# A change to a kernel

A Trainium2 kernel in raw Bass. Each change is traced through the code before it is run; then its result is given, and at the end why.

## The inputs

From the reference program:

~~~python
kernel_name = 'mk_adj_preln_d1_adj_r2_1bcdfb'
_drawn_inputs = setup_inputs
def setup_inputs(seed: int=0):
    np.random.seed(seed)
    _w = jnp.asarray
    def _rec_inputs():
        import jax
        import jax.numpy as jnp
        _gk = jax.random.key(seed)
        x = 7.22e-05 + 1 * jax.random.normal(jax.random.fold_in(_gk, 1), (64, 128, 1024), jnp.float32)
        _a = jax.random.bernoulli(jax.random.fold_in(_gk, 2), 0.015625, (128, 128))
        _a = jnp.logical_or(_a, jnp.swapaxes(_a, -1, -2))
        _a = jnp.logical_or(_a, jnp.eye(128, dtype=bool))
        _af = _a.astype(jnp.float32)
        _af = _af * jax.random.uniform(jax.random.fold_in(_gk, 3), (128, 128), jnp.float32, 0.05, 0.27663)
        adj = _af
        return (x, adj)
    x, adj = _rec_inputs()
    def _L0_gnn_setup():
        import jax, jax.numpy as jnp
        import numpy as np
        N, B, T = (1024, 16, 128)
        key = jax.random.key(seed)
        k1, k2, k3, k4 = jax.random.split(key, 4)
        x = jax.random.normal(k1, (B, T, N), dtype=jnp.float32)
        weight = jax.random.normal(k2, (T, T), dtype=jnp.float32) * (1.0 / np.sqrt(T))
        bias = jax.random.normal(k3, (T,), dtype=jnp.float32) * 0.01
        u = jax.random.uniform(k4, (N * N, 2), dtype=jnp.float32, minval=1e-06, maxval=1.0 - 1e-06)
        gumbel = -jnp.log(-jnp.log(u))
        return {'x': x, 'weight': weight, 'bias': bias, 'gumbel': gumbel}
    _L0_gnn_all = _L0_gnn_setup()
    _L0_gnn_in = {k: v for k, v in _L0_gnn_all.items() if k in ('bias', 'gumbel')}
    del _L0_gnn_all
    return {'x': x, 'adj': adj, 'L0_gnn_bias': _L0_gnn_in['bias'], 'L0_gnn_gumbel': _L0_gnn_in['gumbel']}
def setup_inputs(seed=0):
    import zlib
    import numpy as np
    out = dict(_drawn_inputs(seed))
    spreads = {}
    factors = {'L0_gnn_bias': 6.086, 'L0_gnn_gumbel': 8.0}
    for name, (base, spread) in spreads.items():
        noise = np.random.default_rng([zlib.crc32(name.encode()), seed]).standard_normal(out[name].shape)
        drawn = base * np.exp(spread * noise) if base else spread * noise
        out[name] = jnp.asarray(drawn.astype(out[name].dtype))
    for name, factor in factors.items():
        out[name] = (out[name] * factor).astype(out[name].dtype)
    return out
~~~

## The kernel

This version passes the check below. Parts that the changes do not touch are left out, as marked.

~~~python
from contextlib import ExitStack
import concourse.bass as bass
from concourse import mybir
def bass_preln_graph_layer(
    nc: bass.Bass,
    x: bass.AP,
    adj: bass.AP,
    bias: bass.AP,
    gumbel: bass.AP,
    out: bass.AP,
):
    fp32 = mybir.dt.float32
    fp16 = mybir.dt.float16
    int32 = mybir.dt.int32
# ... lines 15 to 17 left out
    B, T, N = x.shape
    P = 128
    NB = N // P
    HALF = 512
    GROUPS = B // 4
    STREAMED = 3
# ... lines 24 to 30 stand in the diff
        return g if k == STREAMED else GROUPS + STREAMED * g + k
    gumbel_block = gumbel.rearrange("(i p j) c -> i p (j c)", p=P, j=N)
    ctx = ExitStack()
    with ctx:
        def sb(name, shape, dt=fp32):
            return ctx.enter_context(nc.sbuf_tensor(name, shape, dt))
        def sem(name):
            return ctx.enter_context(nc.semaphore(name))
        cache = sb("cache", [P, GROUPS * 2 * N], fp16)
        xw_u = sb("xw_u", [P, STREAMED, 2, N], fp16)
        xring = sb("xring", [P, 8, N])
        region_a = sb("region_a", [P, 8, N])
        hring = sb("hring", [P, STREAMED, N])
        adj_m = sb("adj_m", [P, NB, N], fp16)
        nm_m = sb("nm_m", [P, NB, N], fp16)
        gout = sb("gout", [P, 4, N])
        rs_row = sb("rs_row", [P, N])
        adj_f = adj_m[:, :, :].rearrange("p a n -> p (a n)").bitcast(fp32)
        nm_f = nm_m[:, :, :].rearrange("p a n -> p (a n)").bitcast(fp32)
        b_hi, b_lo = nm_m, adj_m
        a_m = region_a
        x1 = [xring[:, s, :] for s in range(8)] + [region_a[:, s, :] for s in range(8)]
        h1 = [hring[:, s, :] for s in range(3)] + [adj_f[:, s * N:(s + 1) * N] for s in range(4)] + [nm_f[:, 0:N]]
        pool_sum = nm_f[:, N:2 * N]
        goutf = gout[:, :, :].rearrange("p a n -> p (a n)")
        gum = [goutf[:, 0:2 * N], goutf[:, 2 * N:4 * N], nm_f[:, 2 * N:4 * N], nm_f[:, 0:2 * N]]
        sim_h = [region_a[:, s, :] for s in (0, 1)]
        one_m = [region_a[:, s, :] for s in (2, 3)]
        score0 = [region_a[:, s, :] for s in (4, 5)]
        score1 = [region_a[:, s, :] for s in (6, 7)]
# ... lines 61 to 72 stand in the diff
        bias_c = sb("bias_c", [P, 1])
        l1 = sb("l1", [P, 1])
        w_pow = sb("w_pow", [P, 1])
        w_up = sb("w_up", [P, 1])
        w_back = sb("w_back", [P, 1])
        stats = sb("stats", [P, 2, 4, 2, 6])
        mv = sb("mv", [P, 2, 4, 2])
        ve4 = sb("ve4", [P, 2, 4])
        sd = sb("sd", [P, 2, 4])
        y0 = sb("y0", [P, 2, 4])
        nt = sb("nt", [P, 2, 4])
        rstd = sb("rstd", [P, 2, 4])
        nmr = sb("nmr", [P, 2, 4])
        threes = sb("threes", [P, 4])
        zeros = sb("zeros", [P, 4])
        wait_pad = sb("wait_pad", [P, 1])
        col_v = sb("col_v", [P, NB])
        col_s = sb("col_s", [P, NB])
        col_y = sb("col_y", [P, NB])
# ... lines 92 to 109 stand in the diff
        w_turned = sem("w_turned")
        w_scaled = sem("w_scaled")
        w_back_turned = sem("w_back_turned")
        w_ready = sem("w_ready")
        x_loaded = [sem(f"x_loaded{s}") for s in range(16)]
# ... lines 115 to 117 left out
        stats_made = sem("stats_made")
        mv_made = sem("mv_made")
        ve_made = sem("ve_made")
# ... lines 121 to 123 left out
        h_made = sem("h_made")
        h_used = sem("h_used")
        pool_added = sem("pool_added")
        xw_done = sem("xw_done")
        hi_made = sem("hi_made")
        lo_made = sem("lo_made")
        xsum_made = sem("xsum_made")
# ... lines 131 to 134 left out
        diagn_made = sem("diagn_made")
        rnrow_done = sem("rnrow_done")
        xnrm_made = sem("xnrm_made")
# ... lines 138 to 144 left out
        nm_even = sem("nm_even")
        nm_odd = sem("nm_odd")
        common_done = sem("common_done")
        sq_common = sem("sq_common")
        more_than_one = sem("more_than_one")
        a_made = sem("a_made")
        deg_done = sem("deg_done")
        degv_made = sem("degv_made")
# ... lines 153 to 163 stand in the diff
        bhi_made = sem("bhi_made")
        blo_dve = sem("blo_dve")
        blo_pool = sem("blo_pool")
        p_stats = sem("p_stats")
        p_mv = sem("p_mv")
        p_ve = sem("p_ve")
        p_sd = sem("p_sd")
# ... lines 171 to 176 stand in the diff
        main_done = sem("main_done")
        scaled = sem("scaled")
        out_made = sem("out_made")
        out_stored = [sem(f"out_stored{s}") for s in range(4)]
        block = ctx.enter_context(nc.Block())
        def cached_xw(g, part):
            at = (g * 2 + part) * N
            return cache[:, bass.ds(at, N)]
        @block.sync
        def _(sp):
            def load_x(slot, g, k):
                sp.dma_start(x1[slot], x[entry(g, k), :, :]).then_inc(x_loaded[slot], 16)
            def load_gumbel(i):
                sp.dma_start(gum[i % 4], gumbel_block[i, :, :]).then_inc(g_loaded[i % 4], 16)
            load_x(0, 0, 0)
            load_x(1, 0, 1)
            sp.dma_start(w_in, adj).then_inc(w_loaded, 16)
            for s in range(2, 16):
                load_x(s, s // 4, s % 4)
            sp.dma_start(bias_c[:, :], bias.rearrange("(p a) -> p a", a=1)).then_inc(bias_loaded, 16)
            with sp.Fori(1, GROUPS // 4) as it:
                for s in range(16):
                    sp.wait_ge(h_made, it * 16 + (s - 15))
                    load_x(s, it * 4 + s // 4, s % 4)
            for i in range(3):
                load_gumbel(i)
            for s in range(STREAMED):
                sp.wait_ge(h_made, 4 * GROUPS - 15 + s)
            sp.wait_ge(xsum_made, 1)
            load_gumbel(3)
            for i in range(4, NB):
                sp.wait_ge(adj_made, i - 3)
# ... lines 209 to 216 stand in the diff
                sp.wait_ge(out_made, 4 * g + (k + 1))
                sp.dma_start(out[entry(g, k), :, :], gout[:, k, :]).then_inc(out_stored[k], 16)
            with sp.Fori(0, GROUPS // 2 - 1) as it:
                for s in range(8):
                    store(it * 2 + s // 4, s % 4)
                    load_x(s, it * 2 + (s // 4 + 2), s % 4)
            for s in range(8):
                store(GROUPS - 2 + s // 4, s % 4)
            for k in range(4):
                sp.wait_ge(out_stored[k], 16 * GROUPS)
        @block.gpsimd
        def _(pool):
            step = [0]
            def link(ins):
                step[0] += 1
                ins.then_inc(pool_step, 1)
                pool.wait_ge(pool_step, step[0])
            link(nc.gpsimd.memset(ident[:, :], 0.0))
# ... lines 235 to 240 stand in the diff
            nc.gpsimd.memset(pool_sum, 0.0).then_inc(pool_added, 1)
            def newton(q, kk, y_ready, count, signal, base):
                pool.wait_ge(y_ready, count)
                y, v, t, r, m = y0[:, q, 0:kk], ve4[:, q, 0:kk], nt[:, q, 0:kk], rstd[:, q, 0:kk], nmr[:, q, 0:kk]
                nc.gpsimd.tensor_tensor(t, y, y, ALU.mult).then_inc(pool_step, 1)
                pool.wait_ge(pool_step, base + 1)
                nc.gpsimd.tensor_tensor(t, t, v, ALU.mult).then_inc(pool_step, 1)
                pool.wait_ge(pool_step, base + 2)
                nc.gpsimd.tensor_tensor(t, threes[:, 0:kk], t, ALU.subtract).then_inc(pool_step, 1)
                pool.wait_ge(pool_step, base + 3)
                nc.gpsimd.tensor_tensor(r, y, t, ALU.mult).then_inc(pool_step, 1)
                pool.wait_ge(pool_step, base + 4)
                nc.gpsimd.tensor_tensor(m, mv[:, q, 0:kk, 0], r, ALU.mult).then_inc(pool_step, 1)
# ... lines 254 to 267 stand in the diff
                if i >= 2:
                    pool.wait_ge(adj_made, i - 1)
                nc.gpsimd.tensor_tensor(score1[i % 2], one_m[i % 2], gum[i % 4][:, 1:2 * N:2],
# ... lines 271 to 281 stand in the diff
                                        ALU.subtract).then_inc(blo_pool, 1)
            with pool.Fori(1, GROUPS) as g:
                newton(0, STREAMED, p_y0, g + 1, p_rstd, g * 5 + base2)
# ... lines 285 to 292 stand in the diff
                act.wait_ge(xw_done, g + 1)
                nc.scalar.activation(cached_xw(g, 0), xwp[u], ACT.Copy).then_inc(hi_made, 1)
            act.wait_ge(ve_made, 1)
            root(0, 4, sd_made)
            def pass1(it, first, last):
                for u in range(4):
                    g = it * 4 + u
                    act.wait_ge(rstd_made, g + 1)
                    for k in range(4):
                        if not (first and u < 2):
# ... lines 303 to 309 stand in the diff
                        root((u + 1) % 2, 4, sd_made)
                    if not (first and u == 0):
                        hi_cached(g - 1, (u + 1) % 2)
            pass1(0, True, False)
            with act.Fori(1, GROUPS // 4 - 1) as it:
                pass1(it, False, False)
            pass1(GROUPS // 4 - 1, False, True)
            hi_cached(GROUPS - 1, 1)
            act.wait_ge(xsum_made, 1)
            nc.scalar.activation(x_sq, x_sum, ACT.Square).then_inc(sq_made, 1)
            act.wait_ge(normv_made, 1)
            nc.scalar.activation(col_s[:, :], col_v[:, :], ACT.Sqrt).then_inc(norms_made, 1)
            for i in range(NB):
# ... lines 323 to 325 left out
                nc.scalar.activation(sim_h[i % 2], big[i % 2], ACT.Copy, scale=0.5, bias=0.5).then_inc(simh_made, 1)
                act.wait_ge(simh_made, i + 1)
                if i >= 2:
                    act.wait_ge(score1_made, i - 1)
# ... lines 330 to 355 stand in the diff
            hi_streamed(1, 1)
            hi_streamed(2, 2)
            def pass2(it, us):
                for u in us:
                    g = it * 2 + u
                    act.wait_ge(p_ve, g + 2)
                    root(0, STREAMED, p_sd)
# ... lines 363 to 369 stand in the diff
            with act.Fori(0, GROUPS // 2 - 1) as it:
                pass2(it, (0, 1))
            pass2(GROUPS // 2 - 1, (0,))
        @block.vector
        def _(dve):
            step = [0]
            def link(ins):
                step[0] += 1
                ins.then_inc(dve_step, 1)
                dve.wait_ge(dve_step, step[0])
# ... lines 380 to 397 stand in the diff
            link(nc.vector.tensor_scalar(w_pow[:, :].bitcast(int32), l1[:, :].bitcast(int32), EXPONENT, None,
                                         ALU.bitwise_and))
            link(nc.vector.reciprocal(w_up[:, :], w_pow[:, :]))
            link(nc.vector.tensor_scalar(w_up[:, :], w_up[:, :], W_TOP, None, ALU.mult))
# ... lines 402 to 414 stand in the diff
                    more = not (last and u == 3)
                    nxt = (it, u + 1) if u < 3 else (it + 1, 0)
                    if more:
                        tile_moments(*nxt, 0)
                    dve.wait_ge(sd_made, g + 1)
                    nc.vector.reciprocal(y0[:, u % 2, :], sd[:, u % 2, :]).then_inc(y0_made, 1)
# ... lines 421 to 435 stand in the diff
            def refine(v, y):
                link(nc.vector.tensor_tensor(col_t[:, :], y, y, ALU.mult))
                link(nc.vector.tensor_tensor(col_t[:, :], col_t[:, :], v, ALU.mult))
                link(nc.vector.tensor_scalar(col_t[:, :], col_t[:, :], -0.5, 1.5, ALU.mult, ALU.add))
                link(nc.vector.tensor_tensor(y, y, col_t[:, :], ALU.mult))
            dve.wait_ge(norm_done, 1)
            nc.vector.tensor_copy(col_v[:, :], norm_ps).then_inc(normv_made, 1)
            dve.wait_ge(norms_made, 1)
            link(nc.vector.tensor_scalar(col_y[:, :], col_s[:, :], TINY, None, ALU.max))
            link(nc.vector.reciprocal(rnorm[:, :], col_y[:, :]))
            dve.wait_ge(normv_made, 1)
# ... lines 447 to 458 stand in the diff
                if i >= 2:
                    dve.wait_ge(adj_made, i - 1)
                nc.vector.tensor_tensor(score0[i % 2], sim_h[i % 2], gum[i % 4][:, 0:2 * N:2],
                                        ALU.add).then_inc(score0_made, 1)
            make_score0(0)
            for i in range(NB):
                if i + 1 < NB:
                    make_score0(i + 1)
                dve.wait_ge(score1_made, i + 1)
                dve.wait_ge(score0_made, i + 1)
# ... lines 469 to 490 stand in the diff
            link(nc.vector.tensor_scalar(col_y[:, :], col_s[:, :], TINY, None, ALU.max))
            link(nc.vector.reciprocal(dinv[:, :], col_y[:, :]))
            dve.wait_ge(degv_made, 1)
            refine(col_v[:, :], dinv[:, :])
            nc.vector.scalar_tensor_tensor(out=dinv[:, :], in0=col_v[:, :], scalar=0.0, in1=dinv[:, :],
# ... lines 496 to 517 stand in the diff
                scale_block(i)
                if i + 1 < NB:
                    scale_block(i + 1)
                dve.wait_ge(bhi_made, i + 1)
# ... lines 522 to 527 stand in the diff
                g, k = it * 2 + s // 4, s % 4
                dve.wait_ge(main_done, g * 4 + (k + 1))
                if not (first and s < 4):
                    dve.wait_ge(out_stored[k], g * 16)
                nc.vector.scalar_tensor_tensor(out=gout[:, k, :], in0=big[k % 2], scalar=w_back[:, 0:1],
                                               in1=rs_row[:, :], op0=ALU.mult, op1=ALU.mult).then_inc(scaled, 1)
                dve.wait_ge(x_loaded[s], it * 16 + (LOADS1 + 16))
                dve.wait_ge(scaled, g * 4 + (k + 1))
                nc.vector.scalar_tensor_tensor(out=gout[:, k, :], in0=gout[:, k, :], scalar=bias_c[:, 0:1],
                                               in1=x1[s], op0=ALU.add, op1=ALU.add).then_inc(out_made, 1)
            def pass2(it, first, last):
                for u in range(2):
                    g = it * 2 + u
                    more = not (last and u == 1)
                    if more:
# ... lines 543 to 553 stand in the diff
                            lo_streamed(g * 3 + (k + 2), k - 1)
            pass2(0, True, False)
            with dve.Fori(1, GROUPS // 2 - 1) as it:
                pass2(it, False, False)
            pass2(GROUPS // 2 - 1, False, True)
        @block.tensor
        def _(pe):
            pe.wait_ge(consts, 2)
            pe.wait_ge(w_loaded, 16)
            nc.tensor.transpose(wt_ps, w_in, ident[:, :]).then_inc(w_turned, 1)
            pe.wait_ge(w_scaled, 1)
            nc.tensor.transpose(ws_ps, w_t, ident[:, :]).then_inc(w_back_turned, 1)
            pe.wait_ge(w_ready, 1)
            def make_xw(dst, h_tile, signal):
                for j in range(NB):
                    mm = nc.tensor.matmul(dst[:, j * P:(j + 1) * P], h_tile[:, j * P:(j + 1) * P], w_s[:, :],
                                          start=True, stop=True)
                mm.then_inc(signal, 1)
            def pass1(it, first, last):
                for u in range(4):
                    g = it * 4 + u
# ... lines 575 to 589 stand in the diff
            pass1(GROUPS // 4 - 1, False, True)
            def spread(dst, diag, ready, signal):
                pe.wait_ge(ready, 1)
                for j in range(NB):
# ... lines 594 to 606 stand in the diff
                    pe.wait_ge(simh_made, i - 1)
                for c in range(0, N, HALF):
                    mm = nc.tensor.matmul(big[i % 2][:, c:c + HALF], x_nrm[:, i * P:(i + 1) * P],
                                          x_nrm[:, c:c + HALF], start=True, stop=True)
# ... lines 611 to 620 stand in the diff
                for j in range(NB):
                    nc.tensor.matmul(dst[:, j * P:(j + 1) * P], adj_m[:, j, i * P:(i + 1) * P], ident16[:, :],
                                     start=False, stop=False, skip_group_check=True)
# ... lines 624 to 640 stand in the diff
                mm.then_inc(common_done, 1)
# ... lines 642 to 664 stand in the diff
                    if first:
                        pe.wait_ge(bhi_made, j + 1)
                        pe.wait_ge(blo_dve if j % 2 else blo_pool, j // 2 + 1)
                    for xw, parts in ((hi, (b_hi, b_lo)), (lo, (b_hi,))):
                        for part in parts:
                            for c in range(0, N, HALF):
                                mm = nc.tensor.matmul(dst[:, c:c + HALF], xw[:, j * P:(j + 1) * P],
                                                      part[:, j, c:c + HALF],
                                                      start=(j == 0 and xw is hi and part is b_hi),
                                                      stop=(j == NB - 1 and xw is lo))
                mm.then_inc(main_done, 1)
            def pass2(it, first, last):
                for u in range(2):
                    g = it * 2 + u
# ... lines 679 to 685 stand in the diff
                            pe.wait_ge(p_lo, g * 3 + (k + 1))
                            node_product(g, k, xw_u[:, k, 0, :], xw_u[:, k, 1, :], opening and k == 0)
                        else:
# ... lines 689 to 691 left out
                        if k >= 1 and not (last and u == 1):
                            xw_streamed(g * 3 + (k + 2), k - 1)
            pass2(0, True, False)
            with pe.Fori(1, GROUPS // 2 - 1) as it:
                pass2(it, False, False)
            pass2(GROUPS // 2 - 1, False, True)
# ... lines 698 to 717 left out
~~~

## The check

Each version is built for the chip and then run in the instruction-level simulator with its race detector on. The run must end, and the outputs must be finite and agree with the reference within bounds. A version can fail by a data race, a semaphore race, a deadlock, NaN or inf, wrong values, a read of memory that it has not written, or a refusal by the build. The simulator fills memory that was never written with NaN and refuses most reads of bytes that still belong to an earlier tile.

## Change 1, to the kernel above

~~~diff
--- before.py
+++ after.py
@@ -24,7 +24,10 @@
     LN_EPS = 1e-5
     NORM_EPS = 1e-12
     W_TOP = 2.0 ** 9
-    B_TOP = 2.0 ** 14
+    H_UP = 2.0 ** 10
+    B_UP = 2.0 ** 12
+    C_DOWN = 1.0 / 8
+    A_ONE = C_DOWN ** 2
     TINY = 1e-18
     EXPONENT = 0x7F800000
     def entry(g, k):
@@ -61,12 +64,23 @@
         x_sum = xring[:, 4, :]
         x_nrm = xring[:, 5, :]
         x_sq = xring[:, 6, :]
-        diag_c = xring[:, 7, :]
-        diag_r = xring[:, 6, :]
-        c_row = xring[:, 4, :]
+        diag_n = xring[:, 7, :]
+        xring_f = xring[:, :, :].rearrange("p a n -> p (a n)")
+        a_hi = adj_m
+        a_lo = xring_f[:, 4 * N:8 * N].bitcast(fp16).rearrange("p (a n) -> p a n", n=N)
+        h32_first = [gout[:, k + 1, :] for k in range(STREAMED)]
+        h32_later = [region_a[:, k, :] for k in range(STREAMED)]
+        h16 = [hring[:, k, :].bitcast(fp16).rearrange("p (a n) -> p a n", n=N) for k in range(STREAMED)]
+        c_row = gout[:, 0, :]
+        diag_d = gout[:, 1, :]
+        s_row = gout[:, 2, :]
+        pow_row = gout[:, 2, :]
+        dinv_b = gout[:, 3, 0:HALF].bitcast(fp16).rearrange("p (a n) -> p a n", n=P)
         w_in = gout[:, 3, 0:P]
         w_t = gout[:, 3, P:2 * P]
         w_s = sb("w_s", [P, P])
+        w16 = sb("w16", [P, 2, P], fp16)
+        ones16 = sb("ones16", [P, 2], fp16)
         ident = sb("ident", [P, P])
         ident16 = sb("ident16", [P, P], fp16)
         ones = sb("ones", [P, P])
@@ -92,18 +106,16 @@
         col_t = sb("col_t", [P, NB])
         rnorm = sb("rnorm", [P, NB])
         dinv = sb("dinv", [P, NB])
-        s_col = sb("s_col", [P, NB])
-        c_col = sb("c_col", [P, NB])
-        r_col = sb("r_col", [P, NB])
+        dinv_up = sb("dinv_up", [P, NB])
         psum = ctx.enter_context(nc.psum_tensor("psum", [P, 8 * HALF], fp32))
         big = [psum[:, 0:N], psum[:, N:2 * N]]
         xwp = [psum[:, 2 * N:3 * N], psum[:, 3 * N:4 * N]]
         sum_ps = big[0]
         wt_ps = big[1][:, 0:P]
         ws_ps = big[1][:, HALF:HALF + P]
-        norm_ps = xwp[0][:, 0:NB]
+        norm_ps = big[1][:, 0:NB]
         deg_ps = xwp[0][:, 0:NB]
-        s_ps = xwp[0][:, HALF:HALF + NB]
+        sym_ps = big + xwp
         consts = sem("consts")
         w_loaded = sem("w_loaded")
         bias_loaded = sem("bias_loaded")
@@ -153,11 +165,13 @@
         degs_made = sem("degs_made")
         dinv_made = sem("dinv_made")
         s_done = sem("s_done")
-        diagc_made = sem("diagc_made")
-        diagr_made = sem("diagr_made")
-        rcol_made = sem("rcol_made")
-        crow_done = sem("crow_done")
-        rrow_done = sem("rrow_done")
+        ahi_made = sem("ahi_made")
+        alo_pool = sem("alo_pool")
+        alo_dve = sem("alo_dve")
+        dinvb_made = sem("dinvb_made")
+        diagd_made = sem("diagd_made")
+        drow_done = sem("drow_done")
+        srow_made = sem("srow_made")
         crow_made = sem("crow_made")
         rrow_made = sem("rrow_made")
         b_made = sem("b_made")
@@ -171,6 +185,7 @@
         p_y0 = sem("p_y0")
         p_rstd = sem("p_rstd")
         p_h = sem("p_h")
+        p_hlo = sem("p_hlo")
         p_xw = sem("p_xw")
         p_hi = sem("p_hi")
         p_lo = sem("p_lo")
@@ -209,8 +224,7 @@
                 load_gumbel(i)
             for s in range(4):
                 load_x(s, 0, s)
-            sp.wait_ge(b_made, NB)
-            sp.wait_ge(rrow_done, 1)
+            sp.wait_ge(deg_done, 1)
             for s in range(4, 8):
                 load_x(s, 1, s - 4)
             def store(g, k):
@@ -235,6 +249,7 @@
             link(nc.gpsimd.affine_select(out=ident[:, :], in_=ident[:, :], compare_op=ALU.not_equal, fill=1.0,
                                          base=0, pattern=[[-1, P]], channel_multiplier=1))
             nc.gpsimd.tensor_copy(ident16[:, :], ident[:, :]).then_inc(consts, 1)
+            link(nc.gpsimd.memset(ones16[:, :], 1.0))
             nc.gpsimd.memset(ones[:, :], 1.0).then_inc(consts, 1)
             link(nc.gpsimd.memset(threes[:, :], 3.0))
             link(nc.gpsimd.memset(zeros[:, :], 0.0))
@@ -254,14 +269,20 @@
                 pool.wait_ge(pool_step, base + 5)
                 nc.gpsimd.tensor_tensor(m, zeros[:, 0:kk], m, ALU.subtract).then_inc(signal, 1)
             base1 = step[0]
-            with pool.Fori(0, GROUPS // 4) as it:
+            def add(it, u, k):
+                pool.wait_ge(h_made, it * 16 + (4 * u + k + 1))
+                pool.wait_ge(pool_added, it * 8 + (2 * u + k + 1))
+                nc.gpsimd.tensor_tensor(pool_sum, pool_sum, h1[(4 * u + k) % 8], ALU.add).then_inc(pool_added, 1)
+            def pass1(it, first):
                 for u in range(4):
                     newton(u % 2, 4, y0_made, it * 4 + (u + 1), rstd_made, it * 20 + (base1 + 5 * u))
-                    for k in range(2):
-                        pool.wait_ge(h_made, it * 16 + (4 * u + k + 1))
-                        pool.wait_ge(pool_added, it * 8 + (2 * u + k + 1))
-                        nc.gpsimd.tensor_tensor(pool_sum, pool_sum, h1[(4 * u + k) % 8],
-                                                ALU.add).then_inc(pool_added, 1)
+                    if not (first and u == 0):
+                        add(*((it, u - 1) if u else (it - 1, 3)), 1)
+                    add(it, u, 0)
+            pass1(0, True)
+            with pool.Fori(1, GROUPS // 4) as it:
+                pass1(it, False)
+            add(GROUPS // 4 - 1, 3, 1)
             for i in range(NB):
                 pool.wait_ge(onem_made, i + 1)
                 pool.wait_ge(g_loaded[i % 4], 16 * (i // 4 + 1))
@@ -271,11 +292,16 @@
                                         ALU.add).then_inc(score1_made, 1)
             base2 = base1 + 5 * GROUPS
             newton(0, STREAMED, p_y0, 1, p_rstd, base2)
-            pool.wait_ge(rcol_made, 1)
+            for i in range(NB - 2):
+                pool.wait_ge(ahi_made, i + 1)
+                nc.gpsimd.tensor_tensor(a_lo[:, i, :], a_m[:, i, :], a_hi[:, i, :],
+                                        ALU.subtract).then_inc(alo_pool, 1)
+            pool.wait_ge(p_hlo, STREAMED)
+            pool.wait_ge(dinv_made, 1)
             for j in range(NB):
-                last = nc.gpsimd.tensor_scalar(diag_r[:, j * P:(j + 1) * P], ident[:, :], r_col[:, j:j + 1], None,
-                                               ALU.mult)
-            last.then_inc(diagr_made, 1)
+                last = nc.gpsimd.tensor_tensor(diag_d[:, j * P:(j + 1) * P], ident[:, :],
+                                               dinv[:, j:j + 1].to_broadcast([P, P]), ALU.mult)
+            last.then_inc(diagd_made, 1)
             for i in range(0, NB, 2):
                 pool.wait_ge(bhi_made, i + 1)
                 nc.gpsimd.tensor_tensor(b_lo[:, i, :], a_m[:, i, :], b_hi[:, i, :],
@@ -285,8 +311,10 @@
         @block.scalar
         def _(act):
             def normalise(x_tile, h_tile, q, k, signal):
-                nc.scalar.activation(h_tile, x_tile, ACT.Relu, bias=nmr[:, q, k:k + 1],
-                                     scale=rstd[:, q, k:k + 1]).then_inc(signal, 1)
+                ins = nc.scalar.activation(h_tile, x_tile, ACT.Relu, bias=nmr[:, q, k:k + 1],
+                                           scale=rstd[:, q, k:k + 1])
+                if signal is not None:
+                    ins.then_inc(signal, 1)
             def root(q, kk, signal):
                 nc.scalar.activation(sd[:, q, 0:kk], ve4[:, q, 0:kk], ACT.Sqrt).then_inc(signal, 1)
             def hi_cached(g, u):
@@ -303,7 +331,7 @@
                             if k < 2:
                                 act.wait_ge(pool_added, g * 2 + (k - 2))
                             else:
-                                act.wait_ge(h_used, g * 2 + (k - 5))
+                                act.wait_ge(h_used if k == 2 else xw_done, g * 2 - 3 if k == 2 else g - 1)
                         normalise(x1[4 * u + k], h1[(4 * u + k) % 8], u % 2, k, h_made)
                     if not (last and u == 3):
                         act.wait_ge(ve_made, g + 2)
@@ -330,26 +358,33 @@
                 nc.scalar.activation(one_m[i % 2], sim_h[i % 2], ACT.Copy, scale=-1.0, bias=1.0).then_inc(onem_made, 1)
             for i in range(0, NB, 2):
                 act.wait_ge(sym_done, i + 1)
-                nc.scalar.activation(nm_m[:, i, :], big[i % 2], ACT.Sign).then_inc(nm_even, 1)
+                nc.scalar.activation(nm_m[:, i, :], sym_ps[i % 4], ACT.Sign).then_inc(nm_even, 1)
+            def normalise_streamed(x_tile, h32, k):
+                normalise(x_tile, h32, 0, k, None)
+                normalise(x_tile, h16[k][:, 0, :], 0, k, p_h)
             act.wait_ge(p_ve, 1)
             root(0, STREAMED, p_sd)
+            def high_a(i):
+                act.wait_ge(a_made, i + 1)
+                nc.scalar.activation(a_hi[:, i, :], a_m[:, i, :], ACT.Copy).then_inc(ahi_made, 1)
             for i in range(NB):
                 act.wait_ge(common_done, i + 1)
-                nc.scalar.activation(a_m[:, i, :], big[i % 2], ACT.Square).then_inc(sq_common, 1)
+                nc.scalar.activation(a_m[:, i, :], big[i % 2], ACT.Square, scale=C_DOWN).then_inc(sq_common, 1)
+                if i >= 1:
+                    high_a(i - 1)
                 if i < STREAMED:
                     if i == 0:
                         act.wait_ge(p_rstd, 1)
-                    normalise(x1[i], h1[i], 0, i, p_h)
+                    normalise_streamed(x1[i], h32_first[i], i)
+            high_a(NB - 1)
             def hi_streamed(n, k):
                 act.wait_ge(p_xw, n + 1)
-                nc.scalar.activation(xw_u[:, k, 0, :], xwp[1], ACT.Copy).then_inc(p_hi, 1)
+                nc.scalar.activation(xw_u[:, k, 0, :], xwp[1], ACT.Copy, scale=1.0 / H_UP).then_inc(p_hi, 1)
             hi_streamed(0, 0)
             act.wait_ge(degv_made, 1)
             nc.scalar.activation(col_s[:, :], col_v[:, :], ACT.Sqrt).then_inc(degs_made, 1)
-            act.wait_ge(crow_done, 1)
-            nc.scalar.activation(c_row, big[0], ACT.Copy).then_inc(crow_made, 1)
-            act.wait_ge(rrow_done, 1)
-            nc.scalar.activation(rs_row[:, :], big[1], ACT.Copy).then_inc(rrow_made, 1)
+            act.wait_ge(s_done, 1)
+            nc.scalar.activation(s_row, big[0], ACT.Copy, bias=1e-20).then_inc(srow_made, 1)
             for i in range(NB):
                 act.wait_ge(b_made, i + 1)
                 nc.scalar.activation(b_hi[:, i, :], a_m[:, i, :], ACT.Copy).then_inc(bhi_made, 1)
@@ -363,7 +398,7 @@
                     act.wait_ge(p_rstd, g + 2)
                     for k in range(STREAMED):
                         act.wait_ge(p_xw, g * 3 + (k + 1))
-                        normalise(x1[4 * ((u + 1) % 2) + k], h1[k], 0, k, p_h)
+                        normalise_streamed(x1[4 * ((u + 1) % 2) + k], h32_later[k], k)
                     for k in range(STREAMED):
                         act.wait_ge(main_done, g * 4 + (k + 1))
                         hi_streamed(g * 3 + (k + 3), k)
@@ -380,18 +415,24 @@
             def moments(x_tile, q, k, signal):
                 nc.vector.bn_stats(stats[:, q, k, 0, :], x_tile[:, 0:HALF])
                 nc.vector.bn_stats(stats[:, q, k, 1, :], x_tile[:, HALF:N]).then_inc(signal, 1)
-            def variance(q, kk, stats_sem, n_stats, mv_sem, n_mv, ve_sem):
+            def variance(q, kk, up, stats_sem, n_stats, mv_sem, n_mv, ve_sem):
                 dve.wait_ge(stats_sem, n_stats)
                 nc.vector.memset(wait_pad[:, :], 0.0)
                 for k in range(kk):
                     last = nc.vector.bn_aggr(mv[:, q, k, :], stats[:, q, k, :, :])
                 last.then_inc(mv_sem, 1)
                 dve.wait_ge(mv_sem, n_mv)
-                nc.vector.tensor_scalar(ve4[:, q, 0:kk], mv[:, q, 0:kk, 1], LN_EPS, 4.0, ALU.add,
+                nc.vector.tensor_scalar(ve4[:, q, 0:kk], mv[:, q, 0:kk, 1], LN_EPS, 4.0 / up ** 2, ALU.add,
                                         ALU.mult).then_inc(ve_sem, 1)
             def lo_cached(g, u):
                 dve.wait_ge(hi_made, g + 1)
                 nc.vector.tensor_tensor(cached_xw(g, 1), xwp[u], cached_xw(g, 0), ALU.subtract).then_inc(lo_made, 1)
+            def tile_moments(it, u, k):
+                dve.wait_ge(x_loaded[4 * u + k], it * 16 + 16)
+                moments(x1[4 * u + k], u % 2, k, stats_made)
+            for k in range(4):
+                tile_moments(0, 0, k)
+            variance(0, 4, 1.0, stats_made, 4, mv_made, 1, ve_made)
             dve.wait_ge(w_turned, 1)
             link(nc.vector.tensor_reduce(l1[:, :], wt_ps, AX.X, ALU.add, apply_absolute_value=True))
             link(nc.vector.tensor_scalar(l1[:, :], l1[:, :], 1e-30, None, ALU.max))
@@ -402,13 +443,9 @@
             link(nc.vector.tensor_scalar(w_back[:, :], w_pow[:, :], 1.0 / W_TOP, None, ALU.mult))
             nc.vector.tensor_scalar(w_t, wt_ps, w_up[:, 0:1], None, ALU.mult).then_inc(w_scaled, 1)
             dve.wait_ge(w_back_turned, 1)
-            nc.vector.tensor_copy(w_s[:, :], ws_ps).then_inc(w_ready, 1)
-            def tile_moments(it, u, k):
-                dve.wait_ge(x_loaded[4 * u + k], it * 16 + 16)
-                moments(x1[4 * u + k], u % 2, k, stats_made)
-            for k in range(4):
-                tile_moments(0, 0, k)
-            variance(0, 4, stats_made, 4, mv_made, 1, ve_made)
+            link(nc.vector.tensor_copy(w_s[:, :], ws_ps))
+            link(nc.vector.tensor_copy(w16[:, 0, :], w_s[:, :]))
+            nc.vector.tensor_tensor(w16[:, 1, :], w_s[:, :], w16[:, 0, :], ALU.subtract).then_inc(w_ready, 1)
             def pass1(it, first, last):
                 for u in range(4):
                     g = it * 4 + u
@@ -421,15 +458,13 @@
                     if more:
                         for k in range(1, 4):
                             tile_moments(*nxt, k)
-                        variance((u + 1) % 2, 4, stats_made, g * 4 + 8, mv_made, g + 2, ve_made)
+                        variance((u + 1) % 2, 4, 1.0, stats_made, g * 4 + 8, mv_made, g + 2, ve_made)
                     if not (first and u < 2):
                         lo_cached(g - 2, u % 2)
             pass1(0, True, False)
             with dve.Fori(1, GROUPS // 4 - 1) as it:
                 pass1(it, False, False)
             pass1(GROUPS // 4 - 1, False, True)
-            lo_cached(GROUPS - 2, 0)
-            lo_cached(GROUPS - 1, 1)
             dve.wait_ge(h_used, 2 * GROUPS)
             dve.wait_ge(pool_added, 2 * GROUPS + 1)
             nc.vector.tensor_tensor(x_sum, sum_ps, pool_sum, ALU.add).then_inc(xsum_made, 1)
@@ -447,12 +482,14 @@
             refine(col_v[:, :], rnorm[:, :])
             link(nc.vector.tensor_scalar(rnorm[:, :], rnorm[:, :], 1.0 / (B * NORM_EPS), None, ALU.min))
             for j in range(NB):
-                last = nc.vector.tensor_scalar(diag_c[:, j * P:(j + 1) * P], ident[:, :], rnorm[:, j:j + 1], None,
+                last = nc.vector.tensor_scalar(diag_n[:, j * P:(j + 1) * P], ident[:, :], rnorm[:, j:j + 1], None,
                                                ALU.mult)
             last.then_inc(diagn_made, 1)
+            lo_cached(GROUPS - 2, 0)
+            lo_cached(GROUPS - 1, 1)
             dve.wait_ge(rnrow_done, 1)
             dve.wait_ge(xsum_made, 1)
-            nc.vector.tensor_tensor(x_nrm, x_sum, xwp[1], ALU.mult).then_inc(xnrm_made, 1)
+            nc.vector.tensor_tensor(x_nrm, x_sum, big[1], ALU.mult).then_inc(xnrm_made, 1)
             def make_score0(i):
                 dve.wait_ge(simh_made, i + 1)
                 dve.wait_ge(g_loaded[i % 4], 16 * (i // 4 + 1))
@@ -469,22 +506,30 @@
                 nc.vector.tensor_tensor(adj_m[:, i, :], score0[i % 2], score1[i % 2], ALU.is_gt).then_inc(adj_made, 1)
             for i in range(1, NB, 2):
                 dve.wait_ge(sym_done, i + 1)
-                nc.vector.tensor_scalar(nm_m[:, i, :], big[i % 2], 1.0, None, ALU.min).then_inc(nm_odd, 1)
+                nc.vector.tensor_scalar(nm_m[:, i, :], sym_ps[i % 4], 1.0, None, ALU.min).then_inc(nm_odd, 1)
             LOADS1 = 16 * (GROUPS // 4)
             def streamed_moments(q, nth, k, signal):
                 dve.wait_ge(x_loaded[4 * q + k], nth * 16 + (LOADS1 + 16))
                 moments(x1[4 * q + k], 0, k, signal)
             for k in range(STREAMED):
                 streamed_moments(0, 0, k, p_stats)
-            variance(0, STREAMED, p_stats, STREAMED, p_mv, 1, p_ve)
+            variance(0, STREAMED, H_UP, p_stats, STREAMED, p_mv, 1, p_ve)
             dve.wait_ge(p_sd, 1)
             nc.vector.reciprocal(y0[:, 0, 0:STREAMED], sd[:, 0, 0:STREAMED]).then_inc(p_y0, 1)
+            def low_h(n, h32, k):
+                dve.wait_ge(p_h, n + 1)
+                nc.vector.tensor_tensor(h16[k][:, 1, :], h32, h16[k][:, 0, :], ALU.subtract).then_inc(p_hlo, 1)
             for i in range(NB):
                 dve.wait_ge(sq_common, i + 1)
-                nc.vector.scalar_tensor_tensor(out=a_m[:, i, :], in0=a_m[:, i, :], scalar=1.0, in1=a_m[:, i, :],
+                nc.vector.scalar_tensor_tensor(out=a_m[:, i, :], in0=a_m[:, i, :], scalar=A_ONE, in1=a_m[:, i, :],
                                                op0=ALU.is_gt, op1=ALU.mult).then_inc(more_than_one, 1)
                 dve.wait_ge(more_than_one, i + 1)
                 nc.vector.tensor_tensor(a_m[:, i, :], a_m[:, i, :], adj_m[:, i, :], ALU.mult).then_inc(a_made, 1)
+                if 1 <= i <= STREAMED:
+                    low_h(i - 1, h32_first[i - 1], i - 1)
+            for i in (NB - 2, NB - 1):
+                dve.wait_ge(ahi_made, i + 1)
+                nc.vector.tensor_tensor(a_lo[:, i, :], a_m[:, i, :], a_hi[:, i, :], ALU.subtract).then_inc(alo_dve, 1)
             dve.wait_ge(deg_done, 1)
             nc.vector.tensor_copy(col_v[:, :], deg_ps).then_inc(degv_made, 1)
             dve.wait_ge(degs_made, 1)
@@ -496,22 +541,21 @@
                                            op0=ALU.is_gt, op1=ALU.mult).then_inc(dinv_made, 1)
             def lo_streamed(n, k):
                 dve.wait_ge(p_hi, n + 1)
-                nc.vector.tensor_tensor(xw_u[:, k, 1, :], xwp[1], xw_u[:, k, 0, :], ALU.subtract).then_inc(p_lo, 1)
+                nc.vector.scalar_tensor_tensor(out=xw_u[:, k, 1, :], in0=xwp[1], scalar=1.0 / H_UP,
+                                               in1=xw_u[:, k, 0, :], op0=ALU.mult, op1=ALU.subtract).then_inc(p_lo, 1)
+            dve.wait_ge(dinv_made, 1)
+            dve.wait_ge(p_hlo, STREAMED)
+            for i in range(NB):
+                nc.vector.tensor_scalar(dinv_b[:, i, :], ones[:, :], dinv[:, i:i + 1], None,
+                                        ALU.mult).then_inc(dinvb_made, 1)
+            link(nc.vector.tensor_scalar(dinv_up[:, :], dinv[:, :], B_UP, None, ALU.mult))
             lo_streamed(0, 0)
-            dve.wait_ge(s_done, 1)
-            dve.wait_ge(dinv_made, 1)
-            link(nc.vector.tensor_scalar(s_col[:, :], s_ps, 1e-20, None, ALU.max))
-            link(nc.vector.reciprocal(c_col[:, :], s_col[:, :]))
-            link(nc.vector.tensor_scalar(c_col[:, :], c_col[:, :], B_TOP, None, ALU.mult))
-            nc.vector.scalar_tensor_tensor(out=r_col[:, :], in0=s_col[:, :], scalar=1.0 / B_TOP, in1=dinv[:, :],
-                                           op0=ALU.mult, op1=ALU.mult).then_inc(rcol_made, 1)
-            for j in range(NB):
-                last = nc.vector.tensor_scalar(diag_c[:, j * P:(j + 1) * P], ident[:, :], c_col[:, j:j + 1], None,
-                                               ALU.mult)
-            last.then_inc(diagc_made, 1)
+            dve.wait_ge(srow_made, 1)
+            nc.vector.tensor_scalar(c_row.bitcast(int32), s_row.bitcast(int32), -1, EXPONENT, ALU.bitwise_xor,
+                                    ALU.bitwise_and).then_inc(crow_made, 1)
             dve.wait_ge(crow_made, 1)
             def scale_block(i):
-                nc.vector.scalar_tensor_tensor(out=a_m[:, i, :], in0=a_m[:, i, :], scalar=dinv[:, i:i + 1], in1=c_row,
+                nc.vector.scalar_tensor_tensor(out=a_m[:, i, :], in0=a_m[:, i, :], scalar=dinv_up[:, i:i + 1], in1=c_row,
                                                op0=ALU.mult, op1=ALU.mult).then_inc(b_made, 1)
             scale_block(0)
             for i in range(1, NB, 2):
@@ -522,6 +566,11 @@
                 nc.vector.tensor_tensor(b_lo[:, i, :], a_m[:, i, :], b_hi[:, i, :],
                                         ALU.subtract).then_inc(blo_dve, 1)
             lo_streamed(1, 1)
+            link(nc.vector.tensor_scalar(pow_row.bitcast(int32), s_row.bitcast(int32), EXPONENT, None,
+                                         ALU.bitwise_and))
+            dve.wait_ge(drow_done, 1)
+            nc.vector.scalar_tensor_tensor(out=rs_row[:, :], in0=pow_row, scalar=0.5 / B_UP, in1=big[1],
+                                           op0=ALU.mult, op1=ALU.mult).then_inc(rrow_made, 1)
             dve.wait_ge(bias_loaded, 16)
             dve.wait_ge(rrow_made, 1)
             def finish(it, s, first):
@@ -543,11 +592,14 @@
                         nth = it if u == 0 else it + 1
                         for k in range(STREAMED):
                             streamed_moments((u + 1) % 2, nth, k, p_stats)
-                        variance(0, STREAMED, p_stats, g * 3 + 6, p_mv, g + 2, p_ve)
+                        variance(0, STREAMED, H_UP, p_stats, g * 3 + 6, p_mv, g + 2, p_ve)
                         dve.wait_ge(p_sd, g + 2)
                         nc.vector.reciprocal(y0[:, 0, 0:STREAMED], sd[:, 0, 0:STREAMED]).then_inc(p_y0, 1)
                     for k in range(4):
                         finish(it, 4 * u + k, first)
+                        if more and k == 0:
+                            for kk in range(STREAMED):
+                                low_h(g * 3 + (kk + 3), h32_later[kk], kk)
                         if first and u == 0 and k == 0:
                             lo_streamed(2, 2)
                         if more and k >= 1:
@@ -575,15 +627,14 @@
                     for k in (2, 3):
                         h_tile = h1[(4 * u + k) % 8]
                         pe.wait_ge(h_made, g * 4 + (k + 1))
-                        if k == 3:
-                            if not (first and u < 2):
-                                pe.wait_ge(lo_made, g - 1)
-                            make_xw(xwp[u % 2], h_tile, xw_done)
                         for c in range(0, N, HALF):
                             mm = nc.tensor.matmul(sum_ps[:, c:c + HALF], ident[:, :], h_tile[:, c:c + HALF],
                                                   start=(first and u == 0 and k == 2),
                                                   stop=(last and u == 3 and k == 3), skip_group_check=True)
                         mm.then_inc(h_used, 1)
+                    if not (first and u < 2):
+                        pe.wait_ge(lo_made, g - 1)
+                    make_xw(xwp[u % 2], h_tile, xw_done)
             pass1(0, True, False)
             with pe.Fori(1, GROUPS // 4 - 1) as it:
                 pass1(it, False, False)
@@ -594,13 +645,12 @@
                     mm = nc.tensor.matmul(dst[:, j * P:(j + 1) * P], ones[:, :], diag[:, j * P:(j + 1) * P],
                                           start=True, stop=True)
                 mm.then_inc(signal, 1)
-            pe.wait_ge(lo_made, GROUPS)
             pe.wait_ge(sq_made, 1)
             for j in range(NB):
                 mm = nc.tensor.matmul(norm_ps[:, j:j + 1], x_sq[:, j * P:(j + 1) * P], ones[:, 0:1],
                                       start=True, stop=True)
             mm.then_inc(norm_done, 1)
-            spread(xwp[1], diag_c, diagn_made, rnrow_done)
+            spread(big[1], diag_n, diagn_made, rnrow_done)
             pe.wait_ge(xnrm_made, 1)
             for i in range(NB):
                 if i >= 2:
@@ -611,10 +661,11 @@
                 mm.then_inc(sim_done, 1)
             pe.wait_ge(adj_made, NB)
             pe.wait_ge(simh_made, NB)
-            for i in range(NB):
-                if i >= 2:
-                    pe.wait_ge(nm_odd if i % 2 else nm_even, i // 2)
-                dst = big[i % 2]
+            pe.wait_ge(lo_made, GROUPS)
+            for i in range(NB):
+                if i >= 4:
+                    pe.wait_ge(nm_odd if i % 2 else nm_even, i // 2 - 1)
+                dst = sym_ps[i % 4]
                 for c in range(0, N, HALF):
                     nc.tensor.matmul(dst[:, c:c + HALF], ident16[:, :], adj_m[:, i, c:c + HALF],
                                      start=True, stop=False, skip_group_check=True)
@@ -624,17 +675,19 @@
                 nc.tensor.matmul(dst[:, i * P:(i + 1) * P], ident16[:, :], ident16[:, :],
                                  start=False, stop=True, skip_group_check=True).then_inc(sym_done, 1)
             def degree(i):
-                pe.wait_ge(a_made, i + 1)
-                for j in range(NB):
-                    mm = nc.tensor.matmul(deg_ps[:, j:j + 1], a_m[:, i, j * P:(j + 1) * P], ones[:, 0:1],
-                                          start=(i == 0 and j == 0), stop=(i == NB - 1), skip_group_check=True)
+                pe.wait_ge(alo_pool if i < NB - 2 else alo_dve, i + 1 if i < NB - 2 else i - (NB - 3))
+                for part in (a_hi, a_lo):
+                    for j in range(NB):
+                        mm = nc.tensor.matmul(deg_ps[:, j:j + 1], part[:, i, j * P:(j + 1) * P], ones16[:, 0:1],
+                                              start=(i == 0 and j == 0 and part is a_hi),
+                                              stop=(i == NB - 1 and part is a_lo), skip_group_check=True)
                 return mm
-            pe.wait_ge(nm_even, NB // 2)
-            pe.wait_ge(nm_odd, NB // 2)
             for i in range(NB):
                 if i >= 2:
                     pe.wait_ge(sq_common, i - 1)
                 for kb in range(NB):
+                    if i == 0:
+                        pe.wait_ge(nm_odd if kb % 2 else nm_even, kb // 2 + 1)
                     for c in range(0, N, HALF):
                         mm = nc.tensor.matmul(big[i % 2][:, c:c + HALF], nm_m[:, kb, i * P:(i + 1) * P],
                                               nm_m[:, kb, c:c + HALF], start=(kb == 0), stop=(kb == NB - 1))
@@ -642,23 +695,27 @@
                 if i >= 2:
                     degree(i - 2)
             def xw_streamed(n, k):
-                pe.wait_ge(p_h, n + 1)
+                pe.wait_ge(p_hlo, n + 1)
                 if not isinstance(n, int) or n >= 1:
                     pe.wait_ge(p_lo, n)
-                make_xw(xwp[1], h1[k], p_xw)
+                pairs = ((0, 0), (0, 1), (1, 0))
+                for j in range(NB):
+                    for a, b in pairs:
+                        mm = nc.tensor.matmul(xwp[1][:, j * P:(j + 1) * P], h16[k][:, a, j * P:(j + 1) * P],
+                                              w16[:, b, :], start=((a, b) == pairs[0]), stop=((a, b) == pairs[-1]))
+                mm.then_inc(p_xw, 1)
             xw_streamed(0, 0)
             degree(NB - 2)
             degree(NB - 1).then_inc(deg_done, 1)
-            pe.wait_ge(dinv_made, 1)
-            for i in range(NB):
-                for j in range(NB):
-                    mm = nc.tensor.matmul(s_ps[:, j:j + 1], a_m[:, i, j * P:(j + 1) * P], dinv[:, i:i + 1],
-                                          start=(i == 0 and j == 0), stop=(i == NB - 1), skip_group_check=True)
+            pe.wait_ge(sq_common, NB)
+            for i in range(NB):
+                pe.wait_ge(dinvb_made, i + 1)
+                for c in range(0, N, HALF):
+                    mm = nc.tensor.matmul(big[0][:, c:c + HALF], dinv_b[:, i, :], a_hi[:, i, c:c + HALF],
+                                          start=(i == 0), stop=(i == NB - 1))
             mm.then_inc(s_done, 1)
             xw_streamed(1, 1)
-            pe.wait_ge(sq_common, NB)
-            spread(big[0], diag_c, diagc_made, crow_done)
-            spread(big[1], diag_r, diagr_made, rrow_done)
+            spread(big[1], diag_d, diagd_made, drow_done)
             def node_product(g, k, hi, lo, first):
                 dst = big[k % 2]
                 for j in range(NB):
@@ -679,7 +736,7 @@
                     for k in range(4):
                         opening = first and u == 0
                         if opening and k < 2:
-                            pe.wait_ge(rrow_made if k else crow_made, 1)
+                            pe.wait_ge(rrow_made if k else srow_made, 1)
                         else:
                             pe.wait_ge(scaled, g * 4 + (k - 1))
                         if k < STREAMED:
~~~

### Trace

1. Hunks in order.
- Constants: B_TOP goes; H_UP, B_UP, C_DOWN, A_ONE arrive.
- Views: diag_n is xring[7]; a_lo is xring[4..7] as fp16; a_hi is adj_m; h32_first is gout[1..3]; h32_later is region_a[0..2]; h16 lies over hring; c_row, diag_d, s_row, pow_row and dinv_b are in gout. w16 and ones16 are new.
- PSUM: norm_ps moves to big[1]; sym_ps rotates over big and xwp.
- Semaphores: ahi_made, alo_pool, alo_dve, dinvb_made, diagd_made, drow_done, srow_made, p_hlo.
- sync: x loads into slots 4..7 now wait `deg_done`.
- gpsimd: ones16 memset; add(g,1) delayed to the next group; a_lo and diag_d work.
- scalar: the k == 3 slot wait becomes xw_done; streamed tiles normalised twice; scaled square; a_hi copies; s_row.
- vector: first moments precede the weight work; the last two lo_cached move after diag_n; low_h, a_lo, dinv_b, exponent arithmetic.
- tensor: make_xw moves after both sum matmuls of k == 3; fp16 degree, s and streamed products.

2. Pool adds. B = 64 gives GROUPS = 16. pool_added starts at 1 from the memset. add(0,0,0) waits 1, add(0,0,1) waits 2. At it = 1, u = 0 the delayed add is (0,3,1), waiting 0*8+6+1+1 = 8; seven earlier adds plus one make 8. The last, (3,3,1), waits 32 and leaves 33, which is `2 * GROUPS + 1`. The ones16 link raises step[0] before `base1 = step[0]`, so newton's counts follow. The counts agree.

3. h slots in pass 1. Does `h_used if k == 2 else xw_done` cover reuse? Slot (4u+k)%8 returns every two groups. For g = 2, k = 2 the wait is h_used >= 1, met by group 0's k = 2 sum. For k = 3 it is xw_done >= 1, met by group 0's product, which PE issues after the k = 3 sum. Middle g = 9: 15 and 8, both right. ACT's own reuse is closed.

4. The same slots have users after pass 1. The h_used increment of k = 3 now stands before the product:
`mm.then_inc(h_used, 1)` and then `make_xw(xwp[u % 2], h_tile, xw_done)`.
Formerly make_xw stood ahead of that increment, so h_used = 32 covered the product's reads. Now it covers the sum matmuls only. Who relied on it? In the last group, u = 3, k = 3, h_tile is h1[15 % 8] = h1[7] = `nm_f[:, 0:N]`. gum[3] is `nm_f[:, 0:2 * N]`, so the same bytes are the target of load_gumbel(3).

5. What orders that DMA? SP waits h_made up to 4*16-15+2 = 51, then `sp.wait_ge(xsum_made, 1)`, then `load_gumbel(3)`. xsum_made comes from DVE after `dve.wait_ge(h_used, 2 * GROUPS)` and `dve.wait_ge(pool_added, 2 * GROUPS + 1)`. h_used = 32 stands on a matmul ahead of group 15's make_xw. pool_added = 33 comes from Pool reading k = 1 tiles and says nothing about PE's product.

6. Could DVE's earlier program bring the order in? Before the change `lo_cached(GROUPS - 1, 1)` came ahead of x_sum; it waits hi_made >= 16, which ACT raises after xw_done >= 16. That was a second cover, and the diff moves it below diag_n. DVE's last lo_cached before x_sum is g-2 = 13, hi_made >= 14, which reaches xw_done = 14 only. ACT's hi_cached(15, 1) precedes its wait on xsum_made, but SP waits on nothing ACT does afterwards before load_gumbel(3). The next SP wait, adj_made, comes later.

7. So the chain after the last k = 3 sum splits: PE runs eight fp32 matmuls whose stationary operand is h1[7], while DVE adds x_sum and SP starts the write into nm_f[:, 0:2N]. No semaphore joins them. PE also has `pe.wait_ge(lo_made, g - 1)` = 14 in front of make_xw, which can delay its reads further. This is a DMA write against a PE read without order. The pool_sum half of gum[3], nm_f[:, N:2N], is covered, since x_sum itself read it.

8. Other pass 1 tiles at that boundary. load_gumbel(0..2) hit gout and nm_f[:, 2N:4N], disjoint from h1. adj_m is written only after simh_made, behind PE's norm and sim matmuls, which follow the last product. x_sum is in xring[4], last read by ACT before h_made. These close.

9. PSUM moves. norm_ps in big[1] is copied before diagn_made, and spread overwrites it after. sym_ps[2] and [3] are xwp, guarded by `pe.wait_ge(lo_made, GROUPS)`; each reuse at i >= 4 waits nm_even or nm_odd i//2-1: i = 4 waits nm_even 1, i = 7 waits nm_odd 2. The i == 0 waits in the common loop reach 4 each before big[1] is written. deg_ps in xwp[0] starts later.

10. Streamed part. h32_first in gout[1..3] is read by low_h; diag_d, dinv_b and (through s_done) s_row wait for p_hlo >= 3. a_lo over xring[4..7] ends before deg_done, which gates the x loads. alo_pool counts 1..6 and alo_dve 1..2, matching degree(i): i = 6 waits 1, i = 7 waits 2.

11. Values: s with exponent e gives c exponent 255-e, and pow*c = 2, undone by 0.5/B_UP. The square scale gives (c/8)^2 against A_ONE = 1/64, so the more-than-one test stands. H_UP divides out in hi_streamed and lo_streamed. Each new DVE operation has at most one PSUM tensor input, and the Pool operations take SBUF only. How a -1 immediate is accepted by the builder is not stated by the Trainium skill.

12. Weighing: the values and counts traced hold. The fault met first is at the end of pass 1, where load_gumbel(3) can overwrite h1[7] under the last xw product. The missing order exists on every schedule, so a race detector is expected to report it. The forecast is a data race.

Verdict before the run: it fails with a data race (chance of passing: 8 in 100).

### Result

The version failed with a data race.

~~~text
RaceCondition: Single-core race (core 0)
WRITE(nm_m) without proper synchronization with prior op READ(nm_m) which is PE instruction #187, but this WRITE is only synchronized with PE instructions through #186. The current op is SDMA packets on HWDGE queue of SP (qSPDynamicHW) engines 0,1,2,3,4,5,6,7,8,9,10,11,12,13,14,15 (#69 on engine 0).
Prior Instruction I-2497 :  PE Matmult wait:S[lo_made]>=14 out=[dt.float32@psum_set+3072:[[4096, 128], [1, 128]]] in=[dt.float32@w_s_set:[[128, 128], [1, 128]], dt.float32@nm_m_set:[[4096, 128], [1, 128]]] start_tensor_calc=True stop_tensor_calc=True tile_size=(128, 128) tile_position=(0, 0) 
Current Instruction I-252 :  SP DMACopy wait:S[xsum_made]>=1 out=[dt.float32@nm_m_set:[[4096, 128], [1, 2048]]] in=[dt.float32@in_L0_gnn_gumbel_dram_set+786432:[[2048, 128], [1, 2048]]] queue=qSPDynamicHW mode=Copy oob_is_err=True cce_op=AluOpType.bypass single_packet=False ant_dge_precooked=True  update:S[g_loaded3]+=16
~~~

## Trying a fix

Steps 4 to 7 found it. The write into nm_m of 2048 columns is load_gumbel(3). PE #187, waiting lo_made >= 14, is the first matmul of group 15's make_xw, reading h1[7]. xsum_made orders PE only through #186, the last h_used matmul. SP needs xw_done = 16.

~~~diff
--- before.py
+++ after.py
@@ -219,4 +219,5 @@
                 sp.wait_ge(h_made, 4 * GROUPS - 15 + s)
             sp.wait_ge(xsum_made, 1)
+            sp.wait_ge(xw_done, GROUPS)
             load_gumbel(3)
             for i in range(4, NB):
~~~

xw_done rises once per group on the last matmul of make_xw, so 16 covers all reads of h1[7]. No deadlock follows: group 15's product waits only for lo_made >= 14, which DVE raises before x_sum and without this load. Sum and product order stay as changed. The remaining risk is a second fault in the streamed or exponent part that the first one hid; the counts traced there agree. Chance of passing: 83 in 100.

The patched version failed with a data race.

~~~text
PsumBankConflict: PSUM bank conflict (core 0): PE WRITE(psum) and the earlier Activation READ(psum) both use PSUM bank 0, partitions 0-31, and nothing orders them: the earlier instruction is Activation instruction #117 and engine PE is only synchronized with Activation instructions through #116. Two engines may not access one 2048-byte PSUM bank within the same 32-partition quadrant at the same time, reads included and whether or not their bytes overlap (here partitions 0-127 on Activation and 0-127 on PE): the bank is one single-ported RAM per partition and the hardware does not arbitrate. On trn2 the NEFF runs to completion and NRT reports TRAINIUM_NC_ERROR_TYPE_PSUM_COLLISION (NRT_EXEC_COMPLETED_WITH_ERR, code 1004), a colliding read can return corrupted data and a colliding Activation or DVE write is mostly dropped; measured for every pairing of a PE write, an Activation read or write and a DVE read or write in one block, clean across quadrants and across banks. Order the two with a semaphore wait, or put them on different banks. (neuron-cc's scheduler fences such pairs, in a pas
~~~

### A second try, on top of the first

The DMA race is gone; the patch held, and a fault behind it now shows. Bank 0 is the first half of big[0]. Activation runs 64 normalisations, 16 roots, 16 hi_cached copies, two norm operations and 16 sim operations, 114 in all, so #115 to #118 are its Sign reads and #117 is the one for i = 4. It reads sym_ps[0], which is big[0]. The last sym wait on nm_even, at i = 6, asks for 2, that is #116. The change replaced the full waits before the common product by waits per kb. At i = 0, kb = 0 asks only nm_even >= 1, then writes big[0]. Step 9 checked big[1] alone. PE needs nm_even >= 3 before that write. big[1] is first written after both counts reach 4; xwp is used later still.

~~~diff
--- before.py
+++ after.py
@@ -685,4 +685,6 @@
                 return mm
             for i in range(NB):
+                if i == 0:
+                    pe.wait_ge(nm_even, NB // 2 - 1)
                 if i >= 2:
                     pe.wait_ge(sq_common, i - 1)
~~~

NB // 2 - 1 is 3, and the third nm_even increment is Sign for i = 4, the last reader of big[0] before the common product. It needs only sym_done >= 5, already issued on PE, so no deadlock arises. The per-kb waits remain and still cover nm_m and the other banks. The risk is a further fault in the degree, exponent or streamed code; the waits recounted there hold, though some lines are left out. Chance of passing: 82 in 100.

The patched version passed the check.

The pass confirms both waits together in the simulator; the second was not run alone, and the patched version was not run on a chip. The patch cures both races: it orders `load_gumbel(3)` after the last product, and the common product's start after the third Sign, and each of these missing orders was the race itself. The count of 114 assumes that left-out lines 323 to 325 hold no activation. The first try placed a possible hidden fault in the streamed or exponent part; it was at the common product.

## Why change 1 failed

A DMA may overwrite bytes that a compute engine reads only when it is ordered, directly or through other engines' waits, after all of those reads. This follows from the code; the Trainium skill's architecture overview calls unsynchronised access to one memory a real hazard, so a chip could load gumbel values under the read. Before the change the product preceded the last `h_used` increment, and `lo_cached(GROUPS - 1, 1)` before x_sum covered it again.

The second rule is the PSUM page's in the Trainium skill: two engines may not use one bank and quadrant at once, reads included. Full `nm_even` and `nm_odd` waits protected this before.

The trace in hindsight. The forecast of a data race was right, by the right cause. Steps 4 to 7 decided it, and the first message and the run after the first try bear them out.

Step 9 is incomplete: "reach 4 each before big[1] is written" holds for big[1], but the common product writes big[0] first, from kb = 0, and that write was not checked. The trace missed this second race, which the first one hid; the patched version closes it with `pe.wait_ge(nm_even, NB // 2 - 1)`. The doubt in step 11 about the -1 immediate is settled for build and simulator by the pass of the patched version.

To carry over. When a consumer is moved behind a semaphore increment, or a wait that indirectly covered it is moved later, list every writer that reuses its buffer and check that the writer's wait still reaches the last read. When a PSUM rotation is lengthened or a full wait before the next phase is split, check that phase's first write to each slot as well.
